# A change to a kernel

A Trainium2 kernel in raw Bass. Each change is traced through the code before it is run; then its result is given, and at the end why.

## The inputs

From the reference program:

~~~python
kernel_name = 'mk_seq_postln_d1_jaxref_r4_5ff5ba'
~~~

The reference program's inputs, by name, type and shape:

~~~text
L0_attn_x: float32 [4, 1024, 512]
L0_attn_wq: float32 [512, 512]
L0_attn_bq: float32 [512]
L0_attn_wk: float32 [512, 512]
L0_attn_bk: float32 [512]
L0_attn_wv: float32 [512, 512]
L0_attn_bv: float32 [512]
L0_attn_wo: float32 [512, 512]
L0_attn_bo: float32 [512]
L0_ffn_gate_w: float32 [8, 512]
L0_ffn_w_gate: float32 [8, 256, 512]
L0_ffn_w_up: float32 [8, 256, 512]
L0_ffn_w_down: float32 [8, 512, 256]
L0_ffn_sh_gate: float32 [512, 512]
L0_ffn_sh_up: float32 [512, 512]
L0_ffn_sh_down: float32 [512, 512]
L0_ffn_se_gate_w: float32 [1, 512]
~~~

## The kernel

This version passes the check below. Parts that the changes do not touch are left out, as marked.

~~~python
from contextlib import ExitStack
import concourse.bass as bass
from concourse import mybir
ALU = mybir.AluOpType
ACT = mybir.ActivationFunctionType
AX = mybir.AxisListType
F32 = mybir.dt.float32
F32R = mybir.dt.float32r
BF16 = mybir.dt.bfloat16
I32 = mybir.dt.int32
U32 = mybir.dt.uint32
P = 128
B, S, D = 4, 1024, 512
HEADS = 16
HD = D // HEADS
C = D // P
HG = P // HD
G = HEADS // HG
HALF = 512
NHALF = S // HALF
KT = S // P
EPS = 1e-5
STEPS = NHALF * KT
PROJ = 4
TILES = KT // NHALF
BLOCK_PRE = HG * TILES * NHALF
PRE = NHALF * BLOCK_PRE
SLOTS = 4
PROJ_FROM, PROJ_EVERY, PROJ_UNIT = 2, 3, 14
LOW_LATER = 2
ROW_SLOTS = (40, 63)
# ... lines 32 to 37 stand in the diff
TAIL_RING = 4
def side_plan(with_proj):
    plan = [[] for _ in range(STEPS * SLOTS)]
    room = sorted([*range(PRE_UNTIL), *PRE_TWICE])
    assert len(room) == PRE
    for u, slot in enumerate(room):
        plan[slot].append(("pre", u))
    if with_proj:
        for i in range(PROJ * C):
            slot = PROJ_FROM + PROJ_UNIT * (i // C) + PROJ_EVERY * (i % C)
            plan[slot].append(("proj", i))
            if i % C == C - 1:
                plan[slot + LOW_LATER].append(("low", i // C))
    for half, slot in enumerate(ROW_SLOTS):
        plan[slot].append(("row", half))
    place, count = {}, 0
    for slot in plan:
        for i, unit in enumerate(slot):
            place[unit] = count
            slot[i] = (*unit, count)
# ... lines 58 to 63 left out
def attention(nc, x, xT, wkqT, wvT, woT, bq, bk, bv, bo, x2, passed):
    inv_rows = nc.dram_tensor("inv_rows", (HG, HALF), F32, kind="Internal").ap()
    with ExitStack() as ctx:
        def sb(name, shape, dt=F32):
            return ctx.enter_context(nc.sbuf_tensor(name, shape, dt))
        def sem(name):
            return ctx.enter_context(nc.semaphore(name))
        ident = sb("ident", [P, P])
        ones = sb("ones", [P, HD])
        bkq = sb("bkq", [P, 2, G])
        bv_bc = sb("bv_bc", [P, D])
        bo_bc = sb("bo_bc", [P, D])
        stage = sb("stage", [P, 2, HALF])
        wkq_hi = sb("wkq_hi", [P, 2, C, P], F32R)
# ... lines 78 to 90 stand in the diff
        first_wv = ctx_sb[:, 0:2, :].rearrange("p g (a d) -> p (g a) d", d=D)
        def first_w(n):
            return ctx_sb[:, 2 + n, :].rearrange("p (s c o) -> p s c o", s=2, c=C)
        max_half = sb("max_half", [P, HG * KT, NHALF])
        max_q = sb("max_q", [P, HG * KT])
        max_row = sb("max_row", [HG * TILES, NHALF, P], F32R)
        x_nat = probs[:].rearrange("p a h d -> p (a h) d")
        assert 8 * HALF == KT * D
        res = sb("res", [P, 2, D])
        rsum, rinv = res[:, 0, :], res[:, 1, :]
        sum_few = sb("sum_few", [P, HALF // HD])
        inv_few = sb("inv_few", [P, HALF // HD])
# ... lines 103 to 109 left out
        ps_s = ctx.enter_context(nc.psum_tensor("ps_s", [P, RING, HALF], F32))
        ps_ctx = ctx.enter_context(nc.psum_tensor("ps_ctx", [P, HALF], F32))
        ps_sum = ctx.enter_context(nc.psum_tensor("ps_sum", [P, HALF], F32))
        ps_side = ctx.enter_context(nc.psum_tensor("ps_side", [P, TAIL_RING, HALF], F32))
        ps_proj = ps_side[:, SIDE_RING, :]
        const_in = sem("const_in")
        bias_in = sem("bias_in")
        passed_sp = sem("passed_sp")
# ... lines 118 to 120 left out
        w_split = sem("w_split")
# ... lines 122 to 129 left out
        proj_hi = sem("proj_hi")
        proj_free = sem("proj_free")
        stacked = [sem(f"stacked{h}") for h in range(HG)]
        max_made = sem("max_made")
        row_in = [sem(f"row_in{half}") for half in range(NHALF)]
# ... lines 135 to 143 stand in the diff
        rinv_in = sem("rinv_in")
        ctx_done = sem("ctx_done")
        tail_ready = sem("tail_ready")
        tail_free = sem("tail_free")
# ... lines 148 to 151 left out
        var_made = sem("var_made")
        rstd_made = sem("rstd_made")
        x2_ready = sem("x2_ready")
        x2_out = [sem("x2_out0"), sem("x2_out1")]
# ... lines 156 to 163 stand in the diff
            return (m + 1) * SIDE
        def side_in(last, loc, slot):
            g, i = loc // STEPS, loc % STEPS * SLOTS + slot
            if last and g == G - 1:
                return []
            return (PLAN_LAST if last and g == G - 2 else PLAN)[i]
        def places(last, g):
            return PLACE_LAST if last and g == G - 2 else PLACE
        def prologue():
            chunks = [(t, c, None) for t in range(KT) for c in range(C)]
            units = [(0, 0, what) for slot in PLAN for what in slot]
            first = len(chunks) // 4
            yield from chunks[:first]
            done = first
            for i, unit in enumerate(units):
                yield unit
                while done < len(chunks) and (done - first) * len(units) <= i * (len(chunks) - first):
                    yield chunks[done]
                    done += 1
        @block.sync
        def _(sp):
            def load_w(b, n, g):
                for sel in range(2):
                    if g == 1:
                        sp.wait_ge(x_split, b * CHUNKS + 2 * CHUNKS)
                    else:
                        sp.wait_ge(w_split, 2 * n)
                    sp.dma_start(stage[:, sel, :].rearrange("p (c o) -> p c o", c=C), wkqT[g, :, sel]).then_inc(w_in[sel], 16)
            def load_x(b, n, pieces):
                for i in pieces:
                    c, half = i % C, i // C
                    if i < 2:
                        sp.wait_ge(w_split, 2 * n + i + 1)
                    else:
                        sp.wait_ge(x_split, b * CHUNKS + i - 1)
                    sp.sem_inc(passed_sp, 1)
# ... lines 200 to 219 stand in the diff
                    sp.dma_start(to[:, h, :].rearrange("a (j q) -> a j q", q=P).bitcast(F32),
                                 max_row[h * TILES:(h + 1) * TILES, half, :].bitcast(F32)).then_inc(row_in[half], 16)
            def row(m, g, half, last):
                sp.wait_ge(side_free, base_of(m) + places(last, g)[("row", half)] + 1)
                send_rows((g + 1) % 2, half)
            def invert(k, first=False):
                sp.wait_ge(sum_taken, k + 1)
                for h in range(HG):
                    sp.dma_start(sum_few[h * HD:(h + 1) * HD, :],
                                 rsum[h * HD:h * HD + 1, :].rearrange("a (p j) -> a p j", p=HD)).then_inc(few_in, 16)
                sp.wait_ge(inverted, k + 1)
                sp.sem_inc(passed_sp, 1)
                if not first:
                    sp.wait_ge(ctx_done, k)
                sp.dma_start(inv_rows.rearrange("h (p j) -> (h p) j", p=HD), inv_few[:]).then_inc(rows_out, 16)
                sp.wait_ge(rows_out, 16 * (k + 1))
                sp.sem_inc(passed_sp, 1)
                for h in range(HG):
                    sp.dma_start(rinv[h * HD:(h + 1) * HD, :],
                                 inv_rows[h].partition_broadcast(HD)).then_inc(rinv_in, 16)
            def body(b, m, g, last):
                if g:
                    invert((b * G + g) * NHALF - 1)
                if g == 0:
                    sp.wait_ge(x2_out[1], 16 * (b * (KT // 2) + 1))
                    sp.sem_inc(passed_sp, 1)
                invert((b * G + g) * NHALF, g == 0)
                if not (last and g == G - 1):
                    row(m, g, 0, last)
                if not (last and g > 0):
                    load_w(b, m + 3, (g + 3) % G)
                x_chunks = g == 1 and not last
# ... lines 252 to 267 stand in the diff
                                     "a (t p) d -> p (a t) d", p=P)).then_inc(xnat_in[i], 16)
                for t in range(KT):
                    store(b, t)
            def store(b, t):
# ... lines 272 to 274 left out
            for i in range(2):
                sp.sem_inc(x2_out[i], 16)
            sp.dma_start(first_w(0), wkqT[0]).then_inc(x_first[0], 16)
            for i in range(4):
                c, half = i % 2 * 2, i // 2
                sp.dma_start(x_nat[:, 2 * i:2 * i + 2, :],
                             xT[0, :, c:c + 2, half * HALF:(half + 1) * HALF]).then_inc(x_first[i], 16)
                if i == 1:
                    for sel, src in ((0, bk), (1, bq)):
# ... lines 284 to 290 stand in the diff
            load_w(-1, 2, 2)
            spread(1, 1)
            row(-1, -1, 1, False)
            with sp.Fori(0, B - 1) as b:
                for g in range(G):
                    body(b, b * G + g, g, False)
# ... lines 297 to 303 stand in the diff
        def _(pool):
            nc.gpsimd.memset(ident[:], 0.0).then_inc(const_set, 1)
            pool.wait_ge(const_set, 1)
            nc.gpsimd.affine_select(out=ident[:], in_=ident[:], compare_op=ALU.not_equal, fill=1.0, base=0,
                                    pattern=[[-1, P]], channel_multiplier=1).then_inc(const_set, 1)
            pool.wait_ge(const_set, 2)
            nc.gpsimd.memset(ones[:], 1.0).then_inc(const_set, 1)
            for i in range(2):
                pool.wait_ge(const_set, 3 + i)
                nc.gpsimd.memset(k_stack[i][3 * HD:3 * HD + 1, :, :].bitcast(F32), 1.0).then_inc(const_set, 1)
# ... lines 314 to 319 left out
                nc.gpsimd.tensor_tensor(lo, raw, hi.bitcast(F32), ALU.subtract).then_inc(done, 1)
            def split_w(n):
                for sel in range(2):
                    pool.wait_ge(w_in[sel], 16 * (n - 1))
# ... lines 324 to 331 stand in the diff
                    at = (slice(None), c, slice(half * HALF, (half + 1) * HALF))
                    split(x_hi[at], x_lo[at], stage[:, i % 2, :], x_high, b * CHUNKS + i + 1, x_split)
            def projected(n):
                pool.wait_ge(proj_ready, PROJ * (n + 1))
            def normalise(b, g, half):
                k = (b * G + g) * NHALF + half
                out = ctx_sb[:, g, half * HALF:(half + 1) * HALF]
                pool.wait_ge(rinv_in, 16 * HG * (k + 1))
                nc.gpsimd.tensor_tensor(out, out, rinv, ALU.mult).then_inc(ctx_done, 1)
            def add_bo(b):
                for t in range(KT + 1):
                    if t < KT:
                        pool.wait_ge(xnat_in[t // 2], 16 * (b + 1))
                        nc.gpsimd.tensor_tensor(x_nat[:, t, :], x_nat[:, t, :], bo_bc[:],
                                                ALU.add).then_inc(xbias, 1)
# ... lines 347 to 355 left out
            projected(0)
            nc.gpsimd.tensor_copy(wkq_hi[:], first_w(1)).then_inc(w_high, 2)
            pool.wait_ge(w_high, 4)
            nc.gpsimd.tensor_tensor(wkq_lo[:], first_w(1), wkq_hi[:].bitcast(F32), ALU.subtract).then_inc(w_split, 2)
# ... lines 360 to 375 stand in the diff
                batch(b, False)
            batch(B - 1, True)
        @block.tensor
        def _(pe):
            def three(out, terms, first, last):
                for i, (w, m) in enumerate(terms):
                    done = nc.tensor.matmul(out, w, m, start=first and i == 0, stop=last and i == 2)
                return done
            def piece(n, u, c, bank):
                sel, half = u // 2, u % 2
                wh, wl = wkq_hi[:, sel, c, :], wkq_lo[:, sel, c, :]
                xh = x_hi[:, c, half * HALF:(half + 1) * HALF]
                xl = x_lo[:, c, half * HALF:(half + 1) * HALF]
                done = three(bank, ((wh, xh), (wl, xh), (wh, xl)), c == 0, c == C - 1)
                if c == C - 1:
                    done.then_inc(proj_ready, 1)
            def side_unit(b, m, g, kind, u, place):
                at = base_of(m) + place
                bank = ps_side[:, (base_of(g) + place) % SIDE_RING, :]
                par = (g + 1) % 2
                if kind == "proj":
                    n, i, c = m + 2, u // C, u % C
                    if i == 0 and c == 0:
                        pe.wait_ge(w_split, 2 * n + 2)
                    if c == 0:
                        pe.wait_ge(proj_free, PROJ * n + i)
                    if g == 2 and i < NHALF:
                        pe.wait_ge(x_split, (b + 1) * CHUNKS + i * C + c + 1)
                    piece(n, i, c, ps_proj)
                elif kind == "pre":
                    qh, h, j, half = u // BLOCK_PRE, u // (TILES * NHALF) % HG, u // NHALF % TILES, u % NHALF
                    t = qh * TILES + j
                    if qh == 0 and j == 0 and half == 0:
                        pe.wait_ge(stacked[h], SPREAD * (m + 2))
                    if not (isinstance(at, int) and at < SIDE_RING):
                        pe.wait_ge(side_free, at - SIDE_RING + 1)
                    nc.tensor.matmul(bank, q_stack[par][0:3 * HD, h, t * P:(t + 1) * P],
                                     k_stack[par][0:3 * HD, h, half * HALF:(half + 1) * HALF],
                                     start=True, stop=True).then_inc(side_ready, 1)
                elif kind == "row":
                    pe.wait_ge(side_free, at - SIDE_RING + 1)
                    pe.wait_ge(max_made, NHALF * (m + 1) + u + 1)
                    nc.tensor.transpose(bank[0:HG * TILES, 0:P], max_q[:, u * HG * TILES:(u + 1) * HG * TILES],
                                        ident[:]).then_inc(side_ready, 1)
            def scores(b, loc, h):
                g, half, kt = loc // STEPS, loc // KT % NHALF, loc % KT
                par = g % 2
                if loc % KT == 0 and h == 0:
                    pe.wait_ge(row_in[half], 16 * HG * (b * G + g + 1))
                if loc * HG + h >= RING:
                    pe.wait_ge(probs_ready, b * HEADS_B + loc * HG + h - RING + 1)
# ... lines 427 to 447 stand in the diff
                for c in chunks:
                    xh, xl = x_hi[:, c, t * P:(t + 1) * P], x_lo[:, c, t * P:(t + 1) * P]
                    wh, wl = wv_hi[:, c, :], wv_lo[:, c, :]
# ... lines 451 to 460 stand in the diff
                for loc in range(BSTEPS):
                    g = loc // STEPS
                    for slot in range(SLOTS):
                        if loc + 1 < BSTEPS:
                            scores(b, loc + 1, slot)
                        if loc == 0 and slot == 0:
                            pe.wait_ge(tail_free, b * TAIL + KT)
# ... lines 468 to 475 stand in the diff
                if u >= 2:
                    pe.wait_ge(proj_free, u - 1)
                for c in range(C):
                    pe.wait_ge(x_split, u % 2 * C + c + 1)
                    piece(0, u, c, ps_side[:, u % 2, :])
            pe.wait_ge(wv_split, C)
            pe.wait_ge(const_set, 5)
            for t, c, what in prologue():
                if what is None:
# ... lines 485 to 491 stand in the diff
            with pe.Fori(0, B - 1) as b:
                batch(b, False)
# ... lines 494 to 503 stand in the diff
                    if t in (5, 6) and t - 5 + RING < HG:
# ... lines 505 to 514 stand in the diff
                sel, half = u // 2, u % 2
                act.wait_ge(proj_ready, PROJ * n + u + 1)
# ... lines 517 to 523 stand in the diff
                    high(m + 2, u // C, ps_proj, (g + 2) % G)
            def exps(b, loc, h):
# ... lines 526 to 531 stand in the diff
                                     ACT.Exp, scale=HD ** -0.5).then_inc(probs_ready, 1)
# ... lines 533 to 542 stand in the diff
                    act.wait_ge(x2_out[0], 16 * (b * (KT // 2) + 1))
                nc.scalar.activation(rsum, ps_sum[:], ACT.Identity).then_inc(sum_taken, 1)
            def norm(b, t):
                s = t % 2
                act.wait_ge(rstd_made, 2 * (b * KT + t + 1))
                nc.scalar.activation(res[:, s, :], res[:, s, :], ACT.Identity, bias=shift[:, s, :],
                                     scale=rstd[:, s, :]).then_inc(x2_ready, 1)
            def batch(b, last):
                for loc in range(BSTEPS):
                    g = loc // STEPS
                    for slot in range(SLOTS):
                        if loc + 1 < BSTEPS:
                            exps(b, loc + 1, slot)
                        for kind, u, place in side_in(last, loc, slot):
# ... lines 557 to 561 left out
            for i in range(CHUNKS):
                c, half = i % C, i // C
                act.wait_ge(x_first[i // 2], 32 if i < 2 else 16)
                nc.scalar.activation(x_hi[:, c, half * HALF:(half + 1) * HALF], x_nat[:, i, :],
                                     ACT.Copy).then_inc(x_high, 1)
            act.wait_ge(bias_in, 32)
            for u in range(PROJ):
                high(0, u, ps_side[:, u % 2, :], 0)
# ... lines 570 to 574 left out
            for h in range(HG):
                exps(0, 0, h)
            with act.Fori(0, B - 1) as b:
# ... lines 578 to 582 left out
            batch(B - 1, True)
            for t in range(KT):
                norm(B - 1, t)
        @block.vector
        def _(dve):
            def low(n, u, bank, g):
                sel, half = u // 2, slice(u % 2 * HALF, (u % 2 + 1) * HALF)
                dve.wait_ge(proj_hi, n * PROJ + u + 1)
# ... lines 591 to 598 stand in the diff
                bank = ps_side[:, (base_of(g) + place) % SIDE_RING, :]
                if kind == "low":
                    low(m + 2, u, ps_proj, (g + 2) % G)
                elif kind == "pre":
                    dve.wait_ge(side_ready, at + 1)
                    nc.vector.reduce_max(max_half[:, u // 2, u % 2:u % 2 + 1], bank, AX.X).then_inc(side_free, 1)
                    if u % BLOCK_PRE == BLOCK_PRE - 1:
                        n = HG * TILES
                        part = slice(u // BLOCK_PRE * n, (u // BLOCK_PRE + 1) * n)
                        dve.wait_ge(side_free, at + 1)
                        nc.vector.tensor_reduce(out=max_q[:, part], in_=max_half[:, part], axis=AX.X, op=ALU.max,
                                                negate=True).then_inc(max_made, 1)
                elif kind == "row":
                    dve.wait_ge(side_ready, at + 1)
                    if not (isinstance(m, int) and m < 0):
                        dve.wait_ge(row_in[u], 16 * HG * (m + 1))
                    nc.vector.tensor_copy(max_row[:, u, :], bank[0:HG * TILES, 0:P]).then_inc(side_free, 1)
            def invert(k, first=False):
                dve.wait_ge(few_in, 16 * HG * (k + 1))
# ... lines 618 to 629 stand in the diff
                                invert(k if half == 0 else k - NHALF, half == 0 and g == 0)
            def v_tile(u, t, bank):
                dve.wait_ge(tail_ready, u + 1)
                nc.vector.tensor_tensor(v_sb[:, t, :], bank, bv_bc[:], ALU.add).then_inc(tail_free, 1)
            def o_tile(u, b, t, bank):
                s = t % 2
                k = b * KT + t
                dve.wait_ge(tail_ready, u + 1)
                dve.wait_ge(xbias, k + 1)
                dve.wait_ge(x2_out[s], 16 * (b * (KT // 2) + t // 2 + 1))
                if t == 1:
                    dve.wait_ge(ctx_done, (b + 1) * G * NHALF)
                nc.vector.tensor_tensor(res[:, s, :], bank, x_nat[:, t, :], ALU.add).then_inc(tail_free, 1)
                dve.wait_ge(tail_free, u + 1)
                nc.vector.bn_stats(stats[:, s, :], res[:, s, :]).then_inc(ln_chain, 1)
                dve.wait_ge(const_in, CONSTS)
                dve.wait_ge(ln_chain, k + 1)
                nc.vector.bn_aggr(mv[:, s, :], stats[:, s, :]).then_inc(aggr_made, 1)
                dve.wait_ge(aggr_made, k + 1)
                nc.vector.tensor_scalar(minus_mean[:, s, :], mv[:, s, 0:1], -1.0, None, ALU.mult)
                nc.vector.tensor_scalar(var_eps[:, s, :], mv[:, s, 1:2], EPS, None, ALU.add).then_inc(var_made, 1)
            dve.wait_ge(w_high, 2)
            nc.vector.tensor_tensor(wkq_lo[:], first_w(0), wkq_hi[:].bitcast(F32), ALU.subtract).then_inc(w_split, 2)
            for i in range(CHUNKS):
                at = (slice(None), i % C, slice(i // C * HALF, (i // C + 1) * HALF))
                dve.wait_ge(x_high, i + 1)
                nc.vector.tensor_tensor(x_lo[at], x_nat[:, i, :], x_hi[at].bitcast(F32),
                                        ALU.subtract).then_inc(x_split, 1)
            dve.wait_ge(bias_in, 32)
            for u in range(PROJ):
                low(0, u, ps_side[:, u % 2, :], 0)
# ... lines 661 to 663 left out
            dve.wait_ge(const_in, CONSTS)
# ... lines 665 to 670 left out
            with dve.Fori(0, B - 1) as b:
                batch(b, False)
                for t in range(KT):
                    v_tile(b * TAIL + KT + t, t, ps_side[:, t % TAIL_RING, :])
                    if t == 2:
                        invert((b + 1) * G * NHALF - 1)
                for t in range(KT):
                    o_tile(b * TAIL + 2 * KT + t, b, t, ps_side[:, (KT + t) % TAIL_RING, :])
            b = B - 1
            batch(b, True)
            invert((b + 1) * G * NHALF - 1)
            for t in range(KT):
                o_tile(b * TAIL + KT + t, b, t, ps_side[:, t % TAIL_RING, :])
TOKENS = B * S
TT = TOKENS // P
# ... lines 686 to 693 left out
def in_groups(eng, group):
    last = TT // 4 - 1
# ... lines 696 to 700 left out
    group(last - 1, 0, False, False)
    group(last, 1, False, True)
def scores(nc, x2, shared, stage, rw, weights_hi_lo, route, sgate_all, ident):
    with ExitStack() as ctx:
        def sb(name, shape, dt=F32):
            return ctx.enter_context(nc.sbuf_tensor(name, shape, dt))
        def sem(name):
            return ctx.enter_context(nc.semaphore(name))
# ... lines 709 to 711 left out
        x_t = sb("x_r", [P, 4, D])
# ... lines 713 to 716 left out
        ps_t = ctx.enter_context(nc.psum_tensor("pr_t", [P, 4, D], F32))
# ... lines 718 to 731 left out
        def _(sp):
# ... lines 733 to 738 left out
            sp.dma_start(stage[:, 0], shared[0]).then_inc(st_in[0], 16)
# ... lines 740 to 742 left out
            for k in range(1, 3):
                sp.dma_start(stage[:, k], shared[k]).then_inc(st_in[k], 16)
# ... lines 745 to 749 left out
        def _(pool):
            nc.gpsimd.memset(rw_raw[:], 0.0).then_inc(rw_zero, 1)
            for i in range(3 * C):
# ... lines 753 to 755 left out
                nc.gpsimd.tensor_copy(hi, stage[:, k, c, :]).then_inc(st_high, 1)
                pool.wait_ge(st_high, i + 1)
                nc.gpsimd.tensor_tensor(lo, stage[:, k, c, :], hi.bitcast(F32), ALU.subtract).then_inc(st_split, 1)
        @block.tensor
        def _(pe):
# ... lines 761 to 769 left out
            def score(q, g):
# ... lines 771 to 774 left out
                for c in range(C):
                    xh, xl = xT_hi[:, g, c, :], xT_lo[:, g, c, :]
                    for i, (w, m) in enumerate(((rw_hi, xh), (rw_lo, xh), (rw_hi, xl))):
# ... lines 778 to 780 left out
            def back(q, g):
# ... lines 782 to 784 left out
                pe.sem_inc(passed, 1)
# ... lines 786 to 788 left out
            def group(q, g, first, last):
                if first:
                    for s in range(4):
                        turn(q, s)
                if not last:
                    for s in range(4):
                        turn(q + 1, s)
                if first:
                    pe.wait_ge(rw_split, 1)
                score(q, g)
                if not first:
                    back(q - 1, 1 - g)
                if last:
# ... lines 802 to 804 left out
        def _(act):
# ... lines 806 to 812 left out
            def group(q, g, first, last):
                if first:
                    high(q, g)
                if not last:
# ... lines 817 to 823 left out
        def _(dve):
# ... lines 825 to 841 left out
            def group(q, g, first, last):
                if first:
                    low(q, g)
                if not last:
                    low(q + 1, 1 - g)
                take(q, g)
                if not first:
                    read(q - 1)
                if last:
# ... lines 851 to 855 left out
            nc.vector.tensor_scalar(sgate_all[:], th[:], 0.5, 0.5, ALU.mult, ALU.add).then_inc(gate_done, 1)
COVER = 12
EXPERT_SLOTS = 16 * (NT // 4)
def combine_plan():
# ... lines 860 to 868 left out
    return steps, {t: q for q, (t, _) in enumerate(order)}
COMBINE_STEPS, COMBINE_AT = combine_plan()
def feed_forward(nc, x2, sgu_hi, sgu_lo, sd_hi, sd_lo, wgu, wd, base, y, gu_sb, wd_sb, route, sgate_all, weights, pos,
                 tile_expert, table, ident, out, passed):
    with ExitStack() as ctx:
        def sb(name, shape, dt=F32):
            return ctx.enter_context(nc.sbuf_tensor(name, shape, dt))
        def sem(name):
            return ctx.enter_context(nc.semaphore(name))
        def psum(name, shape):
            return ctx.enter_context(nc.psum_tensor(name, shape, F32))
        x_t = sb("x_t", [P, 4, D])
        xT_hi = sb("xT_hi", [P, 2, C, P], F32R)
        xT_lo = sb("xT_lo", [P, 2, C, P], F32R)
        act_g = sb("act_g", [P, 2, D])
        hid = sb("hid", [P, 2, D])
        hT_hi = sb("hT_hi", [P, 2, C, P], F32R)
        hT_lo = sb("hT_lo", [P, 2, C, P], F32R)
        out_t = sb("out_t", [P, 2, D])
        who_all = sb("who_all", [P, NT], I32)
        x_g = sb("x_g", [P, 4, D])
# ... lines 890 to 893 left out
        y_t = sb("y_t", [P, 4, D])
# ... lines 895 to 914 left out
        acc = gu_sb[:, 0:4, 2, :]
# ... lines 916 to 923 left out
        ps_t = psum("ps_t", [P, 2, D])
        ps_gu = psum("ps_gu", [P, 2, D])
        ps_hts = psum("ps_hts", [P, 2, D])
        ps_d = psum("ps_d", [P, 2, D])
# ... lines 928 to 1041 left out
        def _(pool):
# ... lines 1043 to 1057 left out
            pool.sem_inc(passed, 1)
# ... lines 1059 to 1064 left out
            pool.sem_inc(passed, 1)
            for t in range(NT):
                if t >= 4:
                    pool.wait_ge(et_ready, t - 3)
                    pool.sem_inc(passed, 1)
# ... lines 1070 to 1081 left out
            pool.sem_inc(passed, 1)
# ... lines 1083 to 1093 left out
        def _(pe):
# ... lines 1095 to 1105 left out
            def three(out, a, b, c, last_c):
                for i, (w, m) in enumerate(((a[0], b[0]), (a[1], b[0]), (a[0], b[1]))):
# ... lines 1108 to 1142 left out
            def expert_turn(t, s):
# ... lines 1144 to 1146 left out
                elif t == 0:
# ... lines 1148 to 1152 left out
            def expert_up(t, s, e):
# ... lines 1154 to 1156 left out
                elif t == 0:
# ... lines 1158 to 1163 left out
            def expert_turn_hidden(t, s):
# ... lines 1165 to 1167 left out
                elif t == 0:
# ... lines 1169 to 1173 left out
            def expert_down(t, s, e):
# ... lines 1175 to 1177 left out
                elif t == 0:
# ... lines 1179 to 1186 left out
            def step(t, first, last):
                if first:
                    turn(t)
                up(t)
                if not last:
                    turn(t + 1)
                if not first:
# ... lines 1194 to 1226 left out
        def _(act):
# ... lines 1228 to 1259 left out
            def norm(t):
# ... lines 1261 to 1263 left out
                nc.scalar.activation(res[:, s, :], res[:, s, :], ACT.Identity, bias=shift_by[:, s, :],
# ... lines 1265 to 1290 left out
        def _(dve):
# ... lines 1292 to 1309 left out
            def finish(t):
# ... lines 1311 to 1315 left out
                nc.vector.scalar_tensor_tensor(out=out_t[:, t % 2, :], in0=ps_d[:, t % 2, :], scalar=sgate_all[:, t:t + 1],
                                               in1=x_t[:, t % 4, :], op0=ALU.mult, op1=ALU.add).then_inc(base_done, 1)
# ... lines 1318 to 1338 left out
            def combine(t, stored):
# ... lines 1340 to 1346 left out
                nc.vector.scalar_tensor_tensor(out=acc[:, s, :], in0=y_g[:, s, 0, :], scalar=weights[:, 0, t:t + 1],
                                               in1=b_t[:, t % 4, :] if stored else out_t[:, t % 2, :],
                                               op0=ALU.mult, op1=ALU.add).then_inc(first_added, 1)
# ... lines 1350 to 1352 left out
                nc.vector.scalar_tensor_tensor(out=res[:, s, :], in0=y_g[:, s, 1, :], scalar=weights[:, 1, t:t + 1],
                                               in1=acc[:, s, :], op0=ALU.mult, op1=ALU.add).then_inc(added, 1)
# ... lines 1355 to 1360 left out
                nc.vector.tensor_scalar(var_eps[:, s, :], mv[:, s, 1:2], EPS, None, ALU.add).then_inc(var_made, 1)
# ... lines 1362 to 1369 left out
            def pick(scores, largest, chosen):
                link(v.tensor_reduce(out=largest[:], in_=scores, axis=AX.X, op=ALU.max))
                link(v.tensor_tensor(big[0], scores, over_experts(largest[:]), ALU.is_equal))
                link(v.scalar_tensor_tensor(out=big[0], in0=big[0], scalar=-float(E), in1=expert[:],
                                            op0=ALU.mult, op1=ALU.add))
                link(v.tensor_reduce(out=col[2][:], in_=big[0], axis=AX.X, op=ALU.min))
                link(v.tensor_scalar(col[2][:], col[2][:], float(E), None, ALU.add))
# ... lines 1377 to 1382 left out
            def second_choice():
                link(v.tensor_scalar(big[1], one[:, 0], -3.0e38, None, ALU.mult))
                link(v.tensor_scalar(big[2], one[:, 0], -3.0e38, 3.0e38, ALU.mult, ALU.add))
                link(v.tensor_tensor(big[1], big[1], big[2], ALU.add))
                link(v.tensor_tensor(big[1], route[:, :, 0:E], big[1], ALU.min))
                pick(big[1], col[1], one[:, 1])
                link(v.tensor_tensor(big[4], one[:, 0], one[:, 1], ALU.add))
# ... lines 1390 to 1392 left out
            def count():
                dve.wait_ge(exp_done, 1)
                link(v.tensor_scalar(col[6][:], col[4][:], 1.0, None, ALU.add))
# ... lines 1396 to 1399 left out
                src, dst = big[0], big[1]
                first = src
                step = 1
                bufs = [big[1], big[2]]
                while step < TT:
                    dst = bufs[0]
                    bufs.reverse()
                    link(v.tensor_tensor(dst[:, step:, :], src[:, step:, :], src[:, :TT - step, :], ALU.add))
                    link(v.tensor_copy(dst[:, :step, :], src[:, :step, :]))
                    src = dst
# ... lines 1410 to 1480 left out
def moe(nc, x2, shg, shu, shd, rw, wgu, wd, out, passed):
# ... lines 1482 to 1484 left out
    with ExitStack() as ctx:
# ... lines 1486 to 1500 left out
        gu_sb = ctx.enter_context(nc.sbuf_tensor("gu_sb", [P, E, C, 2 * H], F32))
        wd_sb = ctx.enter_context(nc.sbuf_tensor("wd_sb", [P, E, CH, D], F32))
# ... lines 1503 to 1506 left out
        stage = wd_sb[:].rearrange("p e c d -> p (e c) d")[:, 0:3 * C, :].rearrange("p (k c) d -> p k c d", k=3)
# ... lines 1508 to 1515 left out
def kernel(L0_attn_x, L0_attn_wq, L0_attn_bq, L0_attn_wk, L0_attn_bk, L0_attn_wv, L0_attn_bv, L0_attn_wo,
# ... lines 1517 to 1527 left out
    kq = np.stack([turned(L0_attn_wk), turned(L0_attn_wq)])
# ... lines 1529 to 1552 left out
~~~

## The check

Each version is built for the chip and then run in the instruction-level simulator with its race detector on. The run must end, and the outputs must be finite and agree with the reference within bounds. A version can fail by a data race, a semaphore race, a deadlock, NaN or inf, wrong values, a read of memory that it has not written, or a refusal by the build. The simulator fills memory that was never written with NaN and refuses most reads of bytes that still belong to an earlier tile. The race detector takes semaphore waits and drains, with what follows from them, as order. Queue order serves between TensorE's matmuls and transposes, except in the row-tile case below; on another engine it does not order a compute instruction's write after an earlier compute instruction's read, whatever the distance. It also counts as data races, when nothing orders them, two engines on one PSUM bank and 32-partition quadrant, reads included; two matmuls from different row tiles of one tiling mode into one bank and quadrant; and two Pool instructions in which different Q7 cores both read or both write the same 16 partitions, the cores being counted from each operand's start partition. A wait on an engine's compute instruction covers its earlier compute instructions. Most reads of SBUF or PSUM bytes last written under another tensor's name are refused, padding included.

## Change 1, to the kernel above

~~~diff
--- before.py
+++ after.py
@@ -32,6 +32,12 @@
 PRE_TWICE = (15, 31, 47)
 PRE_UNTIL = 61
 INVERT = (36, 24)
+FOLD = 2
+FOLD_DVE = 0
+NORM_AFTER, SPLIT_W_AFTER = (11, 9), 13
+X_AFTER = {(1, 15): (0, 1), (2, 1): (2, 3), (2, 3): (4, 5), (2, 5): (6, 7)}
+def folds(loc):
+    return loc // FOLD * (FOLD - 1) + max(loc % FOLD, 1)
 EXPS_BETWEEN = {3: (0, 1), 4: (2,), 5: (3,)}
 RING = 2
 SIDE_RING = 3
@@ -78,13 +84,15 @@
         wkq_lo = sb("wkq_lo", [P, 2, C, P], F32R)
         wv_hi = sb("wv_hi", [P, C, D], F32R)
         wv_lo = sb("wv_lo", [P, C, D], F32R)
-        wo = sb("wo", [P, C, D])
+        acc = sb("acc", [P, HG, HALF])
+        wo = acc
         x_hi = sb("x_hi", [P, C, S], F32R)
         x_lo = sb("x_lo", [P, C, S], F32R)
-        kq_hi = sb("kq_hi", [P, 2, S], F32R)
-        kq_lo = sb("kq_lo", [P, 2, S], F32R)
-        k_stack = [sb(f"k_stack{i}", [P, HG, S], F32R) for i in range(2)]
-        q_stack = [sb(f"q_stack{i}", [P, HG, S], F32R) for i in range(2)]
+        kq = sb("kq", [P, 4, S], F32R)
+        K_LO, K_HI, Q_HI, Q_LO = range(4)
+        HI, LO = (K_HI, Q_HI), (K_LO, Q_LO)
+        kq_stack = [sb(f"kq_stack{i}", [P, 2, HG, S], F32R) for i in range(2)]
+        k_stack, q_stack = [[stack[:, sel] for stack in kq_stack] for sel in range(2)]
         v_sb = sb("v_sb", [P, KT, D])
         probs = sb("probs", [P, 2, HG, HALF])
         ctx_sb = sb("ctx_sb", [P, G, S])
@@ -135,9 +143,12 @@
         scores_ready = sem("scores_ready")
         probs_ready = sem("probs_ready")
         pv_done = sem("pv_done")
-        ctx_made = sem("ctx_made")
         ctx_taken = sem("ctx_taken")
         sum_taken = sem("sum_taken")
+        sum_done = sem("sum_done")
+        folded = sem("folded")
+        folded_dve = sem("folded_dve")
+        wo_in = sem("wo_in")
         few_in = sem("few_in")
         inverted = sem("inverted")
         rows_out = sem("rows_out")
@@ -156,8 +167,11 @@
         block = ctx.enter_context(nc.Block())
         BSTEPS = G * STEPS
         HEADS_B = HG * BSTEPS
-        SPREAD = 16 * 6
-        CONSTS = 16 * 3
+        SPREAD = 16 * 3
+        CONSTS = 16 * 2
+        SUMS = BSTEPS // FOLD
+        FOLDS = SUMS * (FOLD - 1)
+        FOLD_POOL = HG - FOLD_DVE
         TAIL = 2 * KT
         CHUNKS = C * NHALF
         def base_of(m):
@@ -200,20 +214,16 @@
                     sp.dma_start(stage[:, i % 2, :],
                                  xT[bass.ds(b, 1), :, c, half * HALF:(half + 1) * HALF].rearrange(
                                      "a p t -> (a p) t")).then_inc(x_in[i % 2], 16)
-            def spread(n, par, m=None, between=()):
+            def spread(n, par, m=None):
                 sp.wait_ge(proj_free, PROJ * (n + 1))
                 sp.sem_inc(passed_sp, 1)
                 for h in range(HG):
                     if m is not None:
                         sp.wait_ge(scores_ready, HG * (STEPS * (m + 1) - 1) + h + 1)
                         sp.sem_inc(passed_sp, 1)
-                    for sel, dst, parts in ((0, k_stack[par], (kq_hi, kq_lo, kq_hi)),
-                                            (1, q_stack[par], (kq_hi, kq_hi, kq_lo))):
-                        for r, part in enumerate(parts):
-                            sp.dma_start(dst[r * HD:(r + 1) * HD, h, :].bitcast(F32),
-                                         part[h * HD:(h + 1) * HD, sel, :].bitcast(F32)).then_inc(stacked[h], 16)
-                    for chunk in between[h:h + 1]:
-                        chunk()
+                    for r, parts in enumerate((slice(K_HI, Q_HI + 1), slice(K_LO, Q_HI + 1, 2), slice(K_HI, Q_LO + 1, 2))):
+                        sp.dma_start(kq_stack[par][r * HD:(r + 1) * HD, :, h, :].bitcast(F32),
+                                     kq[h * HD:(h + 1) * HD, parts, :].bitcast(F32)).then_inc(stacked[h], 16)
             def send_rows(par, half):
                 to = q_stack[par][3 * HD:3 * HD + 1, :, half * HALF:(half + 1) * HALF]
                 for h in range(HG):
@@ -252,16 +262,22 @@
                 if x_chunks:
                     load_x(b + 1, m + 3, range(2))
                 if not (last and g >= G - 2):
-                    spread(m + 2, g % 2, m, [
-                        lambda i=i: load_x(b + 1, m + 3, [i]) for i in range(2, 2 + HG)] if x_chunks else ())
+                    spread(m + 2, g % 2, m)
+                if x_chunks:
+                    load_x(b + 1, m + 3, range(2, 4))
                 if not (last and g == G - 1):
                     row(m, g, 1, last)
                 if x_chunks:
-                    load_x(b + 1, m + 3, range(2 + HG, CHUNKS))
-            def tail(b):
+                    load_x(b + 1, m + 3, range(4, CHUNKS))
+                if last and g == 1:
+                    sp.wait_ge(w_split, 2 * B * G)
+                    sp.dma_start(stage[:], woT[:, 0:2, :]).then_inc(wo_in, 16)
+            def tail(b, last=False):
+                sp.wait_ge(sum_done, (b + 1) * SUMS)
+                sp.sem_inc(passed_sp, 1)
+                first = 2 if last else 0
+                sp.dma_start(wo[:, first:C, :], woT[:, first:C, :]).then_inc(wo_in, 16)
                 invert((b + 1) * G * NHALF - 1)
-                sp.wait_ge(pv_done, (b + 1) * BSTEPS)
-                sp.sem_inc(passed_sp, 1)
                 for i in range(KT // 2):
                     sp.dma_start(x_nat[:, 2 * i:2 * i + 2, :],
                                  x[bass.ds(b, 1), 2 * i * P:(2 * i + 2) * P, :].rearrange(
@@ -284,7 +300,7 @@
                         sp.dma_start(bkq[:, sel, :], src).then_inc(bias_in, 16)
             sp.dma_start(first_wv, wvT).then_inc(wv_in, 16)
             sp.dma_start(first_w(1), wkqT[1]).then_inc(wv_in, 16)
-            for t, src in ((bv_bc[:], bv.partition_broadcast(P)), (bo_bc[:], bo.partition_broadcast(P)), (wo[:], woT)):
+            for t, src in ((bv_bc[:], bv.partition_broadcast(P)), (bo_bc[:], bo.partition_broadcast(P))):
                 sp.dma_start(t, src).then_inc(const_in, 16)
             spread(0, 0)
             row(-1, -1, 0, False)
@@ -297,7 +313,7 @@
                 tail(b)
             for g in range(G):
                 body(B - 1, (B - 1) * G + g, g, True)
-            tail(B - 1)
+            tail(B - 1, True)
             for i in range(2):
                 sp.wait_ge(x2_out[i], 16 * (B * KT // 2 + 1))
         @block.gpsimd
@@ -324,8 +340,8 @@
                     pool.sem_inc(passed, 1)
                     split(wkq_hi[:, sel], wkq_lo[:, sel], stage[:, sel, :].rearrange("p (c o) -> p c o", c=C),
                           w_high, 2 * n + sel + 1, w_split)
-            def split_x(b):
-                for i in range(CHUNKS):
+            def split_x(b, chunks):
+                for i in chunks:
                     c, half = i % C, i // C
                     pool.wait_ge(x_in[i % 2], 16 * ((b - 1) * (CHUNKS // 2) + i // 2 + 1))
                     pool.sem_inc(passed, 1)
@@ -360,16 +376,32 @@
             projected(1)
             split_w(2)
             pool.wait_ge(const_in, CONSTS)
+            def fold(b, loc):
+                i, j = loc // FOLD, loc % FOLD
+                for h in range(FOLD_POOL):
+                    pool.wait_ge(probs_ready, b * HEADS_B + HG * loc + h + 1)
+                    if j == 1 and i and h == 0:
+                        pool.wait_ge(sum_done, b * SUMS + i)
+                    if j == 1 and i == 0 and h == 0:
+                        pool.wait_ge(tail_free, b * TAIL + KT)
+                    if j > 1:
+                        pool.wait_ge(folded, (b * FOLDS + folds(loc) - 2) * FOLD_POOL + h + 1)
+                    nc.gpsimd.tensor_tensor(acc[:, h, :], probs[:, (loc - 1) % 2, h, :] if j == 1 else acc[:, h, :],
+                                            probs[:, loc % 2, h, :], ALU.add).then_inc(folded, 1)
             def batch(b, last):
-                for g in range(G):
-                    if g:
+                for loc in range(BSTEPS):
+                    g, at = loc // STEPS, loc % STEPS
+                    if loc % FOLD:
+                        fold(b, loc)
+                    if at == NORM_AFTER[1] and g:
                         normalise(b, g - 1, 1)
-                    normalise(b, g, 0)
-                    if not (last and g > 0):
+                    if at == NORM_AFTER[0]:
+                        normalise(b, g, 0)
+                    if at == SPLIT_W_AFTER and not (last and g > 0):
                         projected(b * G + g + 2)
                         split_w(b * G + g + 3)
-                    if g == 1 and not last:
-                        split_x(b + 1)
+                    if (g, at) in X_AFTER and not last:
+                        split_x(b + 1, X_AFTER[g, at])
                 normalise(b, G - 1, 1)
                 add_bo(b)
             with pool.Fori(0, B - 1) as b:
@@ -427,21 +459,27 @@
                 nc.tensor.matmul(ps_s[:, (loc * HG + h) % RING, :], k_stack[par][0:3 * HD + 1, h, kt * P:(kt + 1) * P],
                                  q_stack[par][0:3 * HD + 1, h, half * HALF:(half + 1) * HALF],
                                  start=True, stop=True).then_inc(scores_ready, 1)
-            def weighted(b, loc, is_sum):
-                g, half, kt = loc // STEPS, loc // KT % NHALF, loc % KT
-                out = ps_sum if is_sum else ps_ctx
-                if not is_sum:
-                    pe.wait_ge(probs_ready, b * HEADS_B + HG * (loc + 1))
+            def weighted(b, loc):
+                g, kt = loc // STEPS, loc % KT
+                pe.wait_ge(probs_ready, b * HEADS_B + HG * (loc + 1))
                 if kt == 0 and loc:
-                    pe.wait_ge(sum_taken if is_sum else ctx_taken, b * G * NHALF + loc // KT)
+                    pe.wait_ge(ctx_taken, b * G * NHALF + loc // KT)
                 for h in range(HG):
-                    lhsT = ones[:] if is_sum else v_sb[:, kt, (g * HG + h) * HD:(g * HG + h + 1) * HD]
-                    done = nc.tensor.matmul(out[h * HD:(h + 1) * HD, :], lhsT, probs[:, loc % 2, h, :],
-                                            start=kt == 0, stop=kt == KT - 1)
-                if is_sum:
-                    done.then_inc(pv_done, 1)
-                elif kt == KT - 1:
-                    done.then_inc(ctx_made, 1)
+                    done = nc.tensor.matmul(ps_ctx[h * HD:(h + 1) * HD, :],
+                                            v_sb[:, kt, (g * HG + h) * HD:(g * HG + h + 1) * HD],
+                                            probs[:, loc % 2, h, :], start=kt == 0, stop=kt == KT - 1)
+                done.then_inc(pv_done, 1)
+            def row_sums(b, loc):
+                kt = loc % KT
+                pe.wait_ge(folded, (b * FOLDS + folds(loc)) * FOLD_POOL)
+                if FOLD_DVE:
+                    pe.wait_ge(folded_dve, (b * FOLDS + folds(loc)) * FOLD_DVE)
+                if kt == FOLD - 1 and loc >= KT:
+                    pe.wait_ge(sum_taken, b * G * NHALF + loc // KT)
+                for h in range(HG):
+                    done = nc.tensor.matmul(ps_sum[h * HD:(h + 1) * HD, :], ones[:], acc[:, h, :],
+                                            start=kt == FOLD - 1, stop=kt == KT - 1)
+                done.then_inc(sum_done, 1)
             def v_tile(u, t, bank, ring, chunks=range(C)):
                 if not (isinstance(u, int) and u < ring) and 0 in chunks:
                     pe.wait_ge(tail_free, u - ring + 1)
@@ -451,10 +489,10 @@
                     done = three(bank, ((xh, wh), (xl, wh), (xh, wl)), c == 0, c == C - 1)
                 if C - 1 in chunks:
                     done.then_inc(tail_ready, 1)
-            def o_tile(u, t, bank):
+            def o_tile(u, t, bank, parts):
                 pe.wait_ge(tail_free, u - TAIL_RING + 1)
                 for g in range(G):
-                    done = nc.tensor.matmul(bank, ctx_sb[:, g, t * P:(t + 1) * P], wo[:, g, :],
+                    done = nc.tensor.matmul(bank, ctx_sb[:, g, t * P:(t + 1) * P], parts[g],
                                             start=g == 0, stop=g == G - 1)
                 done.then_inc(tail_ready, 1)
             def batch(b, last):
@@ -468,8 +506,9 @@
                         for kind, u, place in side_in(last, loc, slot):
                             side_unit(b, b * G + g, g, kind, u, place)
                         if slot == SLOTS - 1:
-                            weighted(b, loc, False)
-                            weighted(b, loc, True)
+                            weighted(b, loc)
+                            if loc % FOLD == FOLD - 1:
+                                row_sums(b, loc)
             for i in range(2):
                 pe.wait_ge(w_split, 2)
             for u in range(PROJ):
@@ -485,7 +524,6 @@
                     v_tile(t, t, ps_s[:, t % RING, :], RING, [c])
                 else:
                     side_unit(-1, -1, -1, *what)
-            pe.wait_ge(const_in, CONSTS)
             pe.wait_ge(tail_free, KT)
             for h in range(HG):
                 scores(0, 0, h)
@@ -494,10 +532,12 @@
                 pe.wait_ge(side_free, base_of(b * G + G))
                 for t in range(KT):
                     v_tile(b * TAIL + KT + t, t, ps_side[:, t % TAIL_RING, :], TAIL_RING)
+                pe.wait_ge(wo_in, 16 * (b + 1))
                 for t in range(KT):
                     if t % (KT // NHALF) == 0:
                         pe.wait_ge(ctx_done, (b + 1) * G * NHALF - (t == 0))
-                    o_tile(b * TAIL + 2 * KT + t, t, ps_side[:, (KT + t) % TAIL_RING, :])
+                    o_tile(b * TAIL + 2 * KT + t, t, ps_side[:, (KT + t) % TAIL_RING, :],
+                           [wo[:, g, :] for g in range(G)])
                     if t == 4:
                         for h in range(RING):
                             scores(b + 1, 0, h)
@@ -505,10 +545,12 @@
                         scores(b + 1, 0, t - 5 + RING)
             b = B - 1
             batch(b, True)
+            pe.wait_ge(wo_in, 16 * (B + 1))
             for t in range(KT):
                 if t % (KT // NHALF) == 0:
                     pe.wait_ge(ctx_done, (b + 1) * G * NHALF - (t == 0))
-                o_tile(b * TAIL + KT + t, t, ps_side[:, t % TAIL_RING, :])
+                o_tile(b * TAIL + KT + t, t, ps_side[:, t % TAIL_RING, :],
+                       [stage[:, 0, :], stage[:, 1, :], wo[:, 2, :], wo[:, 3, :]])
         @block.scalar
         def _(act):
             def high(n, u, bank, g):
@@ -517,7 +559,7 @@
                 if not (isinstance(n, int) and n == 0):
                     for s in stacked:
                         act.wait_ge(s, SPREAD * n)
-                nc.scalar.activation(kq_hi[:, sel, half * HALF:(half + 1) * HALF], bank, ACT.Identity,
+                nc.scalar.activation(kq[:, HI[sel], half * HALF:(half + 1) * HALF], bank, ACT.Identity,
                                      bias=bkq[:, sel, g:g + 1]).then_inc(proj_hi, 1)
             def side_unit(m, g, kind, u, place):
                 if kind == "proj" and u % C == C - 1:
@@ -526,6 +568,10 @@
                 act.wait_ge(scores_ready, b * HEADS_B + HG * loc + h + 1)
                 if loc >= 2:
                     act.wait_ge(pv_done, b * BSTEPS + loc - 1)
+                    if h < FOLD_POOL:
+                        act.wait_ge(folded, (b * FOLDS + folds(loc - 2) - 1) * FOLD_POOL + h + 1)
+                    else:
+                        act.wait_ge(folded_dve, (b * FOLDS + folds(loc - 2) - 1) * FOLD_DVE + h - FOLD_POOL + 1)
                 elif h == 0:
                     act.wait_ge(tail_free, b * TAIL + KT // 2 * (loc + 1))
                 nc.scalar.activation(probs[:, loc % 2, h, :], ps_s[:, (loc * HG + h) % RING, :],
@@ -533,10 +579,10 @@
             def take(b, loc):
                 k = b * G * NHALF + loc // KT
                 g, half = loc // STEPS, loc // KT % NHALF
-                act.wait_ge(ctx_made, k + 1)
+                act.wait_ge(pv_done, b * BSTEPS + loc + 1)
                 nc.scalar.activation(ctx_sb[:, g, half * HALF:(half + 1) * HALF], ps_ctx[:],
                                      ACT.Identity).then_inc(ctx_taken, 1)
-                act.wait_ge(pv_done, b * BSTEPS + loc + 1)
+                act.wait_ge(sum_done, b * SUMS + (loc + 1) // FOLD)
                 if loc >= KT:
                     act.wait_ge(few_in, 16 * HG * k)
                 else:
@@ -591,8 +637,8 @@
                 if not (isinstance(n, int) and n == 0):
                     for s in stacked:
                         dve.wait_ge(s, SPREAD * n)
-                nc.vector.scalar_tensor_tensor(out=kq_lo[:, sel, half], in0=bank, scalar=bkq[:, sel, g:g + 1],
-                                               in1=kq_hi[:, sel, half].bitcast(F32), op0=ALU.add,
+                nc.vector.scalar_tensor_tensor(out=kq[:, LO[sel], half], in0=bank, scalar=bkq[:, sel, g:g + 1],
+                                               in1=kq[:, HI[sel], half].bitcast(F32), op0=ALU.add,
                                                op1=ALU.subtract).then_inc(proj_free, 1)
             def side_unit(m, g, kind, u, place):
                 at = base_of(m) + place
@@ -618,12 +664,26 @@
                 if not first:
                     dve.wait_ge(rows_out, 16 * k)
                 nc.vector.reciprocal(inv_few[:], sum_few[:]).then_inc(inverted, 1)
+            def fold(b, loc):
+                i, j = loc // FOLD, loc % FOLD
+                for h in range(FOLD_POOL, HG):
+                    dve.wait_ge(probs_ready, b * HEADS_B + HG * loc + h + 1)
+                    if j == 1 and i and h == FOLD_POOL:
+                        dve.wait_ge(sum_done, b * SUMS + i)
+                    if j == 1 and i == 0 and h == FOLD_POOL:
+                        dve.wait_ge(tail_free, b * TAIL + KT)
+                    if j > 1:
+                        dve.wait_ge(folded_dve, (b * FOLDS + folds(loc) - 2) * FOLD_DVE + h - FOLD_POOL + 1)
+                    nc.vector.tensor_tensor(acc[:, h, :], probs[:, (loc - 1) % 2, h, :] if j == 1 else acc[:, h, :],
+                                            probs[:, loc % 2, h, :], ALU.add).then_inc(folded_dve, 1)
             def batch(b, last):
                 for loc in range(BSTEPS):
                     g = loc // STEPS
                     for slot in range(SLOTS):
                         for kind, u, place in side_in(last, loc, slot):
                             side_unit(b * G + g, g, kind, u, place)
+                        if slot == 1 and loc % FOLD:
+                            fold(b, loc)
                         for half, at in enumerate(INVERT):
                             k = (b * G + g) * NHALF + half
                             if loc % STEPS * SLOTS + slot == at and (g or half == 0):
~~~

### Trace

1. Hunks in order.
   - Constants: FOLD=2, FOLD_DVE=0, normalise and split positions, `folds`.
   - Buffers: `acc` [P,4,512] with `wo = acc`; `kq` [P,4,S] replaces kq_hi/kq_lo; `kq_stack` holds k and q stacks.
   - Semaphores: `ctx_made` goes; `sum_done`, `folded`, `folded_dve`, `wo_in` come.
   - Counts: SPREAD 96→48, CONSTS 48→32, SUMS=FOLDS=32, FOLD_POOL=4.
   - SP: `spread` has three DMAs per head; x loads move; `wo` is loaded in `tail`, part of it into `stage` in the last batch; the `pv_done` wait goes.
   - Pool: `split_x` in pairs, new `fold`, batch rewritten by loc.
   - PE: `weighted` without sums, `row_sums`, `o_tile` with `parts`, `const_in` wait removed.
   - ACT: kq indices, `folded` waits, `take` waits. DVE: kq indices, an empty `fold`.

2. Space per partition: wo 8 KiB becomes acc 8 KiB; kq 8+8 becomes 16; four stacks of 16 become two of 32. No growth.

3. Does the strided spread give the same rows? `slice(1,3)` is K_HI,Q_HI; `slice(0,3,2)` is K_LO,Q_HI; `slice(1,4,2)` is K_HI,Q_LO. The k rows are hi, lo, hi and the q rows hi, hi, lo, as before. Dim 0 of each side steps single partitions and later dims stay in the row. Three DMAs of 16 make 48 per head, equal to SPREAD, and waiters ask for whole multiples. `high` and `low` wait `SPREAD * n` before overwriting `kq`. Row 96 (max row and ones) keeps its indices through the `stack[:, sel]` views.

4. Fold counts. `folds(0)=folds(1)=1`, `folds(2)=folds(3)=2`, `folds(62)=folds(63)=32`. Pool folds on odd loc, 4 increments each. `exps(b,2,h)` waits folded ≥ h+1, which is fold(1) of head h, reader of both probs slots. `exps(b,3,h)` waits the same; `exps(b,4,h)` waits 4+h+1, fold(3). At loc 63, `folds(61)=31` gives 30·4+h+1, fold(61). `row_sums(1)` waits 4, `row_sums(63)` waits 128 within a batch. Could `folded_dve` be waited for in vain? `h < FOLD_POOL` always holds, and `if FOLD_DVE` is false.

5. Reuse of acc. Fold(3) starts after `sum_done` ≥ 1, row_sums(1). Fold i=31 waits 31, the previous sum. The wait sits at h=0, and Pool issues the later heads behind it. Fold reads probs of loc−1 and loc; its `probs_ready` wait for loc covers ACT's earlier exps. Two neighbouring Pool folds touch different heads, with all operands on partitions 0-127, so each Q7 core stays on its own partitions. Write after write on one head goes Pool → folded → PE → sum_done → Pool.

6. acc against wo at the batch edge. SP waits `sum_done, (b + 1) * SUMS`, then loads wo, so PE's reads and Pool's writes of acc have finished. PE waits `wo_in` 16(b+1). Next batch's first fold waits `tail_free, b * TAIL + KT`: for b=1 this is 24, which is 8 prologue v tiles, 8 v tiles and 8 o tiles. Each follows `tail_ready` of PE's last reading matmul. For b=0 the value is 8, the prologue v tiles; acc has no earlier reader. Alias names: `wo` is the same tensor object, so no foreign name is read.

7. Last batch and stage. The stage DMA follows `w_split` ≥ 2·16=32. Splits n=0..15 add 2 each, the last at g=0 of batch 3 (`b*G+g+3`=15), so 32 is reached and the stage readers are done. Nothing later loads stage, since `load_w` and `load_x` are skipped. `wo_in`: three batches give 48, stage 64, tail 80, and PE waits 16(B+1)=80, the full total. PE's earlier wait of 48 cannot be met by the stage DMA, which comes only after Pool's work in batch 3. `parts` are stage 0, 1 and wo 2, 3, matching `first = 2`.

8. Removed `pv_done` wait before the x_nat DMA into probs. row_sums(63) is issued after weighted(63) on PE; the Trainium skill says in its TensorE page that MATMULs start and complete in program order. The `sum_done` wait therefore covers PV reads, and through `folded` also Pool's reads of probs. Closed.

9. PSUM. ps_sum is written at loc 1,3,5,7 with start at kt=1 and stop at kt=7. `take(7)` waits sum_done 4 and pv_done 8. row_sums(9) waits sum_taken 1; weighted(8) waits ctx_taken 1. At loc 1 of a later batch no wait is printed; is ACT's last read ordered? PE's o_tile t=4 waited `ctx_done` (b+1)·8, which follows normalise, rinv, invert and sum_taken of that last read. Ordered. The four heads write separate quadrants with full-K operands.

10. Pool stalls as a source of deadlock. normalise(g,0) runs after fold at position 11; DVE inverts at slot 36, position 9, so exps for position 9 and 10 must not need fold 11: they need folds 7 and 9. normalise(g−1,1) runs at position 9; DVE inverts at slot 24, position 6. SP's invert k waits ctx_done k, the previous normalise, at position 11 or 9 earlier. At position 13 Pool waits the projections, whose last unit is slot 2+42+9=53, position 13 slot 1. By then PE needs only folds up to 11 for the scores it must issue. SP loads w after row slot 40, position 10.

11. x chunks. Pool splits 0,1 at loc 31, 2,3 at 33, 4,5 at 35, 6,7 at 37. PE needs chunk 0 at loc 32 slot 2, chunk 2 at loc 34 slot 0, chunk 4 at loc 36 slot 0, chunk 6 at loc 37 slot 2. Fold(37) needs only probs 37 (scores issued at PE loc 36) and row_sums(35), so chunk 6 arrives. SP load i waits chunk i−2: load 2 waits 8(b+1)+1, load 7 waits chunk 5 at loc 35. Then SP starts invert 3, wanted by DVE at loc 38 slot 0; the chain has no back edge. Row 1 (slot 63, loc 31) sits after loads 2 and 3, which need only Pool at loc 31. x_hi overwrite at loc 31 follows `projected(b*G+3)` at loc 29, the last reader of the old x. stage: loads 0,1 wait `w_split` of n=m+3, split at loc 29.

12. Removed PE wait on `const_in`. It guarded wo, now under `wo_in`; `ones` is guarded by `const_set` 5 in the prologue. Pool and DVE wait CONSTS=32 for bv and bo, two DMAs. The fold operands are SBUF F32, legal on Pool. Left-out ACT lines around `take` and the tail cannot be checked, yet the printed waits need nothing new of them.

13. Forecast: no fault found. The riskiest new access is the wo DMA into acc, with the next batch's fold over it; `sp.wait_ge(sum_done, (b + 1) * SUMS)` and `pool.wait_ge(tail_free, b * TAIL + KT)` close both sides. The remaining doubt is Pool's ordering with SP around the x chunks.

Verdict before the run: it passes the check (chance of passing: 84 in 100).

### Result

The version passed the check. It also gave the right result on a Trainium2 chip.

## Why change 1 passed

A near version deadlocked:

~~~text
DeadlockException: Deadlock detected!
simulate(): machine quiescent with 9 timeline(s) still parked — deadlock:
  The program has branches, so an instruction said to be still to come may never run.
  Core 0: ACT is stuck at I-7817 (Activation, kernel.py:584): ctx_made (Sem135) is 0 and must be >= 1. Nothing found on this core adds to it.
  Core 0: PL is stuck at I-1032 (RegisterAlu, just before kernel.py:390): probs_ready (Sem133) is 36 and must be >= 37. ACT I-7543 (Activation, kernel.py:578) adds 1 on each pass of its loop, and ACT is stuck in that loop at I-7817; 507 more instructions would add to it.
[cut]
~~~

From that version to this one:

~~~diff
--- before.py
+++ after.py
@@ -144,5 +144,4 @@
         probs_ready = sem("probs_ready")
         pv_done = sem("pv_done")
-        ctx_made = sem("ctx_made")
         ctx_taken = sem("ctx_taken")
         sum_taken = sem("sum_taken")
@@ -581,5 +580,5 @@
                 k = b * G * NHALF + loc // KT
                 g, half = loc // STEPS, loc // KT % NHALF
-                act.wait_ge(ctx_made, k + 1)
+                act.wait_ge(pv_done, b * BSTEPS + loc + 1)
                 nc.scalar.activation(ctx_sb[:, g, half * HALF:(half + 1) * HALF], ps_ctx[:],
                                      ACT.Identity).then_inc(ctx_taken, 1)
~~~

The weakest place is the first context hand-off, PE to ACT. The change rewrites `weighted` and drops its `done.then_inc(ctx_made, 1)`; `take` must therefore wait on something that still rises. It waits `act.wait_ge(pv_done, b * BSTEPS + loc + 1)`. The new `weighted` puts `done.then_inc(pv_done, 1)` on the fourth head's matmul at every loc, so for b=0, loc=7 the wait is 8 and is met after the eighth. The Trainium skill's TensorE page has MATMULs complete in program order, so 8 covers all earlier ps_ctx writes of that half.

The near version kept `act.wait_ge(ctx_made, k + 1)`. Its message says ctx_made is 0, must be >= 1, and "Nothing found on this core adds to it": k=0, the first `take`. ACT had finished exps 0 to 8, 9·4=36. Pool's fold at loc 9, head 0, wants 4·9+0+1=37, exactly the second line. Pool is a consequence.

The deciding rule, that a wait needs a printed increment able to reach its value, comes from the code and the message. Before the change the same wait was safe because `weighted` incremented ctx_made at `kt == KT - 1`. The near version was not run on a chip; no increment exists there either, so it would likely hang.

The trace in hindsight. Step 9 held the deciding value, "take(7) waits sum_done 4 and pv_done 8", recounted as (7+1)//2=4 and 0+7+1=8. It did not name the producer of pv_done or ask who had fed ctx_made, so the near version's danger was closed without being tested; step 13 chose another access as riskiest. Step 12 said openly that left-out ACT lines were not checked. The result settles step 13's remaining doubt, Pool's ordering with SP around the x chunks, for the simulator; the reported chip run gave the right result.

To carry over. When a change rewrites a producing routine and drops one of its increments, find every wait on that semaphore and check that each was moved to one the new routine still raises to the needed value.
